# Last group's residual sum moved from the Pool engine to the Vector engine per batch half, with an earlier first comb replication on the Tensor engine

A Trainium2 kernel in raw Bass, reviewed for correctness before it was run.

## The reference

~~~python
import numpy as np
import jax
import jax.numpy as jnp
def _softmax(x, axis=-1):
    return jax.nn.softmax(x, axis=axis)
def _gelu(x):
    return jax.nn.gelu(x, approximate=True)
def _silu(x):
    return jax.nn.silu(x)
def _sigmoid(x):
    return jax.nn.sigmoid(x)
def _layernorm(x, axis=-1, eps=1e-05):
    m = jnp.mean(x, axis=axis, keepdims=True)
    v = jnp.var(x, axis=axis, keepdims=True)
    return (x - m) / jnp.sqrt(v + eps)
def _scatter_add(tgt, idx, src, axis=0):
    return tgt.at[idx].add(src)
def _segment_sum(src, seg, n):
    return jax.ops.segment_sum(src, seg, n)
kernel_name = 'mk_adj_ffn_d1_adj_r2_c25afa'
def setup_inputs(seed: int=0):
    np.random.seed(seed)
    _w = jnp.asarray
    def _rec_inputs():
        import jax
        import jax.numpy as jnp
        _gk = jax.random.key(seed)
        x = 7.22e-05 + 1 * jax.random.normal(jax.random.fold_in(_gk, 1), (16, 512, 128), jnp.float32)
        _a = jax.random.bernoulli(jax.random.fold_in(_gk, 2), 0.00390625, (512, 512))
        _a = jnp.logical_or(_a, jnp.swapaxes(_a, -1, -2))
        _a = jnp.logical_or(_a, jnp.eye(512, dtype=bool))
        _af = _a.astype(jnp.float32)
        _af = _af * jax.random.uniform(jax.random.fold_in(_gk, 3), (512, 512), jnp.float32, 0.05, 0.000976562)
        adj = _af
        return (x, adj)
    x, adj = _rec_inputs()
    def _L0_gnn_setup():
        import jax, jax.numpy as jnp
        import numpy as np
        N_STEPS = 8
        SPATIAL_SCALE = 1.0
        key = jax.random.key(seed)
        ks = jax.random.split(key, 6)
        B, N, D = (32, 512, 128)
        x = jax.random.normal(ks[0], (B, N, D), dtype=jnp.float32)
        adj_mx = jax.random.uniform(ks[1], (N, N), dtype=jnp.float32) / N
        alpha_train = jnp.ones((N,), dtype=jnp.float32)
        w = jnp.eye(D, dtype=jnp.float32) + 0.01 * jax.random.normal(ks[2], (D, D), dtype=jnp.float32)
        d = jax.random.uniform(ks[3], (D,), dtype=jnp.float32)
        fc_in_w = jax.random.normal(ks[4], (D, D), dtype=jnp.float32) * (1.0 / np.sqrt(D))
        fc_in_b = jnp.zeros((D,), dtype=jnp.float32)
        return {'x': x, 'adj_mx': adj_mx, 'alpha_train': alpha_train, 'w': w, 'd': d, 'fc_in_w': fc_in_w, 'fc_in_b': fc_in_b, 'vt': 0}
    _L0_gnn_all = _L0_gnn_setup()
    _L0_gnn_in = {k: v for k, v in _L0_gnn_all.items() if k in ('alpha_train', 'w', 'd', 'fc_in_w', 'fc_in_b')}
    del _L0_gnn_all
    def _L0_ffn_setup():
        import jax, jax.numpy as jnp
        import numpy as np
        NUM_EXPERTS = 8
        TOP_K = 2
        B, S, D = (8, 4096, 128)
        def _moe(tokens, router_w, w1, b1, w2, b2):
            N = tokens.shape[0]
            E = router_w.shape[0]
            logits = tokens.astype(jnp.float32) @ router_w.astype(jnp.float32).T
            probs = jax.nn.softmax(logits, axis=-1)
            rw, re = jax.lax.top_k(probs, TOP_K)
            if TOP_K > 1:
                rw = rw / jnp.maximum(rw.sum(-1, keepdims=True), 1e-12)
            rw = rw.astype(tokens.dtype)
            combine = jnp.zeros((N, E), tokens.dtype).at[jnp.arange(N)[:, None], re].set(rw)
            out = tokens
            for e in range(E):
                h = jax.nn.gelu(tokens @ w1[e] + b1[e], approximate=False)
                y = h @ w2[e] + b2[e]
                out = out + combine[:, e:e + 1] * y
            return out
        key = jax.random.key(seed)
        ks = jax.random.split(key, 4)
        scale = 1.0 / np.sqrt(D).astype(np.float32)
        return {'input_embeddings': jax.random.normal(ks[0], (B, S, D), jnp.float32), 'router_w': jax.random.normal(ks[1], (NUM_EXPERTS, D), jnp.float32) * scale, 'w1': jax.random.normal(ks[2], (NUM_EXPERTS, D, D), jnp.float32) * scale, 'b1': jnp.zeros((NUM_EXPERTS, D), jnp.float32), 'w2': jax.random.normal(ks[3], (NUM_EXPERTS, D, D), jnp.float32) * scale, 'b2': jnp.zeros((NUM_EXPERTS, D), jnp.float32)}
    _L0_ffn_all = _L0_ffn_setup()
    _L0_ffn_in = {k: v for k, v in _L0_ffn_all.items() if k in ('router_w', 'w1', 'b1', 'w2', 'b2')}
    del _L0_ffn_all
    return {'x': x, 'adj': adj, 'L0_gnn_alpha_train': _L0_gnn_in['alpha_train'], 'L0_gnn_w': _L0_gnn_in['w'], 'L0_gnn_d': _L0_gnn_in['d'], 'L0_gnn_fc_in_w': _L0_gnn_in['fc_in_w'], 'L0_gnn_fc_in_b': _L0_gnn_in['fc_in_b'], 'L0_ffn_router_w': _L0_ffn_in['router_w'], 'L0_ffn_w1': _L0_ffn_in['w1'], 'L0_ffn_b1': _L0_ffn_in['b1'], 'L0_ffn_w2': _L0_ffn_in['w2'], 'L0_ffn_b2': _L0_ffn_in['b2']}
def reference(x, adj, L0_gnn_alpha_train, L0_gnn_w, L0_gnn_d, L0_gnn_fc_in_w, L0_gnn_fc_in_b, L0_ffn_router_w, L0_ffn_w1, L0_ffn_b1, L0_ffn_w2, L0_ffn_b2):
    import jax
    import jax.numpy as jnp
    def _L0_gnn_ref(x, adj_mx, alpha_train, w, d, fc_in_w, fc_in_b, vt):
        import jax, jax.numpy as jnp
        import numpy as np
        N_STEPS = 8
        SPATIAL_SCALE = 1.0
        x0 = jax.lax.stop_gradient(x)
        h = jnp.einsum('bnd,ed->bne', x, fc_in_w) + fc_in_b
        alph = jax.nn.sigmoid(alpha_train)[:, None]
        d_clamped = jnp.clip(d, 0.0, 1.0)
        w_eff = w * d_clamped @ w.T
        dt = jnp.float32(SPATIAL_SCALE / N_STEPS)
        def euler_step(h, _):
            ax = jnp.einsum('nm,bmd->bnd', adj_mx, h)
            f = alph * 0.5 * (ax - h) + h @ w_eff - h + x0
            return (h + dt * f, None)
        h, _ = jax.lax.scan(euler_step, h, None, length=N_STEPS)
        return h
    def _L0_ffn_ref(input_embeddings, router_w, w1, b1, w2, b2):
        import jax, jax.numpy as jnp
        import numpy as np
        NUM_EXPERTS = 8
        TOP_K = 2
        B, S, D = (8, 4096, 128)
        def _moe(tokens, router_w, w1, b1, w2, b2):
            N = tokens.shape[0]
            E = router_w.shape[0]
            logits = tokens.astype(jnp.float32) @ router_w.astype(jnp.float32).T
            probs = jax.nn.softmax(logits, axis=-1)
            rw, re = jax.lax.top_k(probs, TOP_K)
            if TOP_K > 1:
                rw = rw / jnp.maximum(rw.sum(-1, keepdims=True), 1e-12)
            rw = rw.astype(tokens.dtype)
            combine = jnp.zeros((N, E), tokens.dtype).at[jnp.arange(N)[:, None], re].set(rw)
            out = tokens
            for e in range(E):
                h = jax.nn.gelu(tokens @ w1[e] + b1[e], approximate=False)
                y = h @ w2[e] + b2[e]
                out = out + combine[:, e:e + 1] * y
            return out
        b, s, d = input_embeddings.shape
        tokens = input_embeddings.reshape(b * s, d)
        return _moe(tokens, router_w, w1, b1, w2, b2).reshape(b, s, d)
    x = x + _L0_gnn_ref(_layernorm(x, axis=-1), adj, L0_gnn_alpha_train, L0_gnn_w, L0_gnn_d, L0_gnn_fc_in_w, L0_gnn_fc_in_b, 0)
    x = x + _L0_ffn_ref(_layernorm(x, axis=-1), L0_ffn_router_w, L0_ffn_w1, L0_ffn_b1, L0_ffn_w2, L0_ffn_b2)
    return x
_drawn_inputs = setup_inputs
def setup_inputs(seed=0):
    import zlib
    import numpy as np
    out = dict(_drawn_inputs(seed))
    spreads = {'L0_gnn_alpha_train': (1.0, 0.6),
     'L0_gnn_fc_in_b': (0.0, 0.1),
     'L0_ffn_b1': (0.0, 0.446),
     'L0_ffn_b2': (0.0, 0.307)}
    factors = {'adj': 3.03}
    for name, (base, spread) in spreads.items():
        noise = np.random.default_rng([zlib.crc32(name.encode()), seed]).standard_normal(out[name].shape)
        drawn = base * np.exp(spread * noise) if base else spread * noise
        out[name] = jnp.asarray(drawn.astype(out[name].dtype))
    for name, factor in factors.items():
        out[name] = (out[name] * factor).astype(out[name].dtype)
    return out
~~~

## The kernel before

This version passed the check below.

Parts that the change does not touch are left out, as marked.

~~~python
import concourse.bass as bass
from concourse import mybir
from contextlib import ExitStack
from math import comb as binomial
FP32 = mybir.dt.float32
F32R = mybir.dt.float32r
I32 = mybir.dt.int32
ALU = mybir.AluOpType
ACT = mybir.ActivationFunctionType
AX = mybir.AxisListType
P = 128
STEPS = 8
DT = 1.0 / STEPS
EPS = 1e-5
BABY = 3
LAG = 5
RING = 6
def build(nc, x, adj, alpha, w, d, fc_w, fc_b, router_w, w1, b1, w2, b2, comb_rows, x0_rows, z_rows, res_rows, out):
    B, N, D = x.shape
    E = router_w.shape[0]
    NT = N // P
    GB = 2
    GROUPS = B // GB
    T = NT * GB
    ITEMS = GB * E
    W = GB * D
    C = 2 * E
    R = 32
    H = N // 2
    K = STEPS + 1
    assert D == P and K == BABY * BABY and N == 512
    ctx = ExitStack()
    with ctx:
        def sb(name, shape, dt=FP32):
            return ctx.enter_context(nc.sbuf_tensor(name, shape, dt))
        def sem(name):
            return ctx.enter_context(nc.semaphore(name))
# ... lines 38 to 43 left out
        LT = sb("LT", [P, BABY, 2, NT, N], F32R)
        M = sb("M", [P, 2, BABY, BABY, D], F32R)
# ... lines 46 to 61 left out
        GT = sb("GT", [P, GB, BABY, 2, N], F32R)
        y1s = GT[:, 1].rearrange("p i s n -> p (i s n)")[:, 0:2 * T * D] \
            .rearrange("p (s t b c) -> p s t b c", s=2, t=NT, b=GB)
        Q = sb("Q", [P, BABY, NT, GB, D])
# ... lines 66 to 69 left out
        SK = scr[:, 0]
        crep = scr[:, 1]
        z = scr[:, 0, 0:T, :].rearrange("p (t b) c -> p t b c", b=GB)
        res = scr[:, 1, 0:T, :].rearrange("p (t b) c -> p t b c", b=GB)
        bn = sb("bn", [P, 2, T, 6])
        mv = sb("mv", [P, 2, 3, T])
# ... lines 76 to 112 left out
        bank = [ctx.enter_context(nc.psum_tensor(f"bank{i}", [P, 512], FP32)) for i in range(8)]
# ... lines 114 to 146 left out
        xq_ready = sem("xq_ready")
        h8_mm, x1_add = sem("h8_mm"), sem("x1_add")
        z_ready, res_ready = sem("z_ready"), sem("res_ready")
        zt_mm, zt_hi, zt_lo = sem("zt_mm"), sem("zt_hi"), sem("zt_lo")
        z_kept, zq_in, z_turned = sem("z_kept"), [sem(f"zq_in{b}") for b in range(GB)], sem("z_turned")
# ... lines 152 to 163 left out
        RT_OWN = 17
        MASKED = -3.0e38
        GT_BANK = [3, 2, 0, 1]
        Y1_BANK = [3, 2, 0, 1]
        H8_BANK = [4, 5, 6, 7]
        REP_ITEMS = [0, 2, 6, 8, 14]
        REP_BANK, REP_PE = [3, 7], 6
        Z_SCALE, Z_AT = 5, [8, 10]
        BY_PE = GROUPS - 2
        ROUTE_AT = [0, 1, 3, 4]
        UP_BANK, SUM_BANK = [4, 5, 6], [0, 1]
        X0_BANK, X0_SETUP = [0, 5], [6, 7]
        CREP_BANK, FR_BANK, V2_BANK = [1, 3, 2], [3, 0, 7], 3
        ZT_FIRST = [7, 6]
        ZT_BANK, OT_BANK, LG_BANK = [7, 3], [2, 0], 7
# ... lines 179 to 195 left out
        def _(sp):
# ... lines 197 to 217 left out
            def keep_res(h):
                sp.wait_ge(res_ready, h + 1)
                for b in range(GB):
                    sp.dma_start(res_rows[b].rearrange("(t p) c -> p t c", p=P), res[:, :, b, :]).then_inc(res_kept, 16)
            def blocks_of_res(h):
                sp.wait_ge(res_kept, 32 * h + 32)
# ... lines 224 to 256 left out
            def blocks_of_z(g):
                for b in range(GB):
                    sp.wait_ge(z_ready, GB * g + b + 1)
                    sp.dma_start(z_rows[b].rearrange("(t p) c -> p t c", p=P), z[:, :, b, :]).then_inc(z_kept, 16)
                sp.wait_ge(z_kept, 32 * g)
# ... lines 262 to 267 left out
            def expert_weights(h, g=None, more=False):
# ... lines 269 to 276 left out
                if more:
                    keep_x0(g + 1)
                if g is not None:
                    sp.wait_ge(q_ready, T * g + T)
                else:
                    sp.wait_ge(sc_ready, ITEMS * h)
                sp.wait_ge(comb_stored, 64 * h + 64)
                if g is not None:
                    replicate(h, 0, 2, 0, 0)
                    if more:
# ... lines 287 to 289 left out
                replicate(h, 2, 2, 0, 6)
                if g is not None:
                    sp.wait_ge(h8_mm, NT * g + NT)
                replicate(h, 3, 6, 1, 0)
# ... lines 294 to 300 left out
            next_x(2)
            with sp.Fori(1, GROUPS - 2) as g:
                expert_weights(g - 1, g, True)
                next_x(g + 2)
                blocks_of_z(g)
                store_blocks(g - 1)
            for g in range(GROUPS - 2, GROUPS):
                expert_weights(g - 1, g, g < GROUPS - 1)
                if g < GROUPS - 1:
                    blocks_of_z(g)
                    store_blocks(g - 1)
            expert_weights(GROUPS - 1)
            for h in range(GROUPS - 2, GROUPS):
                store(h)
            sp.wait_ge(out_stored, 1 + 128 * BY_PE + 32 * (GROUPS - BY_PE))
        @block.gpsimd
        def _(pool):
# ... lines 318 to 326 left out
            def variance(n, g):
# ... lines 328 to 330 left out
                nc.gpsimd.tensor_tensor(mv[:, n, 0:3:2, :].rearrange("p k t -> p t k"), bn[:, n, :, 1:3],
                                        bn[:, n, :, 4:6], ALU.add).then_inc(ln_sums[n], 1)
                pool.wait_ge(ln_sums[n], 3 * g + 1)
                nc.gpsimd.tensor_tensor(mv[:, n, 0, :], mv[:, n, 0, :], nhalf[:, :], ALU.mult)
                nc.gpsimd.tensor_scalar(mv[:, n, 2, :], mv[:, n, 2, :], 1.0 / D, EPS, ALU.mult, ALU.add)
                nc.gpsimd.tensor_scalar(ve[:, n, :], mv[:, n, 1, :], 0.25, None, ALU.mult).then_inc(ln_sums[n], 1)
                pool.wait_ge(ln_sums[n], 3 * g + 2)
                nc.gpsimd.tensor_tensor(mv[:, n, 1, :], mv[:, n, 1, :], ve[:, n, :], ALU.mult).then_inc(ln_sums[n], 1)
                pool.wait_ge(ln_sums[n], 3 * g + 3)
                nc.gpsimd.tensor_tensor(ve[:, n, :], mv[:, n, 1, :], mv[:, n, 2, :], ALU.add).then_inc(ln_ve[n], 1)
            def inverse_root(n, g):
                variance(n, g)
                pool.wait_ge(ln_ve[n], g + 1)
                nc.gpsimd.tensor_tensor(rstd[:, n, :], ve[:, n, :], nhalf[:, :], ALU.pow).then_inc(ln_rstd[n], 1)
                pool.wait_ge(ln_rstd[n], 2 * g + 1)
                nc.gpsimd.tensor_tensor(shift[:, n, :], mv[:, n, 0, :], rstd[:, n, :], ALU.mult).then_inc(ln_rstd[n], 1)
            def turned_out(h, b):
                pool.wait_ge(resq_in, 64 * h + 64)
                pool.wait_ge(y_turned, GB * h + b + 1)
                turned = outs[:, b, :, :].rearrange("p t c -> p (t c)")
                nc.gpsimd.tensor_tensor(turned, turned, resq[:, b, :], ALU.add).then_inc(out_add, 1)
            def residual(h):
                pool.wait_ge(z_ready, GB * h + GB)
                if isinstance(h, int) and h > BY_PE:
                    pool.wait_ge(out_add, 1 + GB * h)
                elif isinstance(h, int):
                    pool.wait_ge(res_kept, 32 * h)
                else:
                    pool.wait_ge(out_add, 1 + GB * h)
                nc.gpsimd.tensor_tensor(res, x1, z, ALU.add).then_inc(res_ready, 1)
            inverse_root(0, 0)
            def iteration(g, first=False, final=False):
                if not first:
                    residual(g - 1)
                if not final:
                    inverse_root(0, g + 1)
                inverse_root(1, g)
                if not first and not final:
                    for b in range(GB):
                        turned_out(g - 1, b)
            iteration(0, first=True)
            with pool.Fori(1, GROUPS - 1) as g:
                iteration(g)
            iteration(GROUPS - 1, final=True)
            residual(GROUPS - 1)
        @block.scalar
        def _(act):
            def high(dst, src):
                return nc.scalar.activation(dst, src, ACT.Copy)
            act.wait_ge(cols_ready, 1)
            nc.scalar.activation(node[:, 0, :], cols[:, A_COL:A_COL + NT], ACT.Exp, scale=-1.0).then_inc(sig_exp, 1)
            def scale_x0(g):
                act.wait_ge(ln_rstd[0], 2 * g + 2)
                for t in range(T):
                    last = nc.scalar.activation(x0[:, t // GB, t % GB, :], xn[:, t // GB, t % GB, :], ACT.Identity,
                                                bias=shift[:, 0, t:t + 1], scale=rstd[:, 0, t:t + 1])
                last.then_inc(x0_ready, 1)
            def high_x0(g):
                act.wait_ge(x0_ready, g + 1)
                for b in range(GB):
                    high(x0s[:, 0, :, b], x0[:, :, b]).then_inc(x0_hi, 1)
            def copy_x(g):
                act.wait_ge(x0_ready, g + 1)
                if not (isinstance(g, int) and g == 0):
                    act.wait_ge(xq_ready, g)
                high(xg[:, :, :, :], xn[:, :, :, :]).then_inc(xg_copied, 1)
            def high_x0t(g, banks=X0_BANK):
                for b in range(GB):
                    act.wait_ge(x0t_mm, GB * g + b + 1)
                    high(GT[:, b, 0, 0, :], bank[banks[b]][:, :]).then_inc(x0t_hi, 1)
            def high_turned(g):
                for b in range(GB):
                    act.wait_ge(x0_turned, GB * (g - 2) + b + 1)
                    high(GT[:, b, 0, 0, :], x0t[:, b, :]).then_inc(x0t_hi, 1)
            def high_gt(g, k, turn):
                act.wait_ge(gt_mm, 2 * GB * g + turn + 1)
                high(GT[:, k // 2, 1 + k % 2, 0, :], bank[GT_BANK[k]][:, :]).then_inc(gt_hi, 1)
            def high_lt(k, tiles=range(NT)):
# ... lines 409 to 457 left out
            def scale_z(g, b, t):
                if t == 0:
                    act.wait_ge(ln_rstd[1], 2 * g + 2)
                k = GB * t + b
                last = nc.scalar.activation(z[:, t, b, :], x1[:, t, b, :], ACT.Identity,
                                            bias=shift[:, 1, k:k + 1], scale=rstd[:, 1, k:k + 1])
                if t == NT - 1:
                    last.then_inc(z_ready, 1)
            def item_high(h, i):
                act.wait_ge(sc_ready, ITEMS * h + i + 1)
# ... lines 468 to 470 left out
            def experts(h, g=None, more=False):
                for i in range(ITEMS):
# ... lines 473 to 476 left out
                    nc.scalar.activation(hid[:, i % 2, :], bank[UP_BANK[i % 3]][:, :], ACT.Gelu,
                                         bias=cols[:, B1_COL + e:B1_COL + e + 1]).then_inc(gelu_done, 1)
                    if i == 1 and g is None:
                        copy_comb(h)
                    if i >= 1:
                        item_high(h, i - 1)
                    if Z_SCALE < i <= Z_SCALE + NT and g is not None:
                        scale_z(g, 1, i - Z_SCALE - 1)
                    if i - 1 in Z_AT and g is not None and not more:
                        high_z(1, Z_AT.index(i - 1))
                    if i == ITEMS - 4 and not more:
                        copy_sum(h, 0)
                item_high(h, ITEMS - 1)
                if more:
                    high_turned(g + 1)
                if g is not None and not more:
                    route_tanh(g)
                if not more:
# ... lines 495 to 498 left out
            def iteration(g, first=False, final=False):
# ... lines 500 to 515 left out
                if first:
# ... lines 517 to 521 left out
                    high_gt(g + 1, 2, 2)
                else:
                    experts(g - 1, g, not final)
                    if not final:
                        for k in range(3):
                            high_gt(g + 1, k, k)
            iteration(0, first=True)
            with act.Fori(1, GROUPS - 1) as g:
                iteration(g)
            iteration(GROUPS - 1, final=True)
            experts(GROUPS - 1)
        @block.vector
        def _(dve):
# ... lines 535 to 545 left out
            def normalise(n, dst, src, t):
                return v.tensor_scalar(dst[:, t // GB, t % GB, :], src[:, t // GB, t % GB, :],
                                       mv[:, n, 0, t:t + 1], rstd[:, n, t:t + 1], ALU.add, ALU.mult)
            def scale_first_x0():
                dve.wait_ge(ln_rstd[0], 1)
# ... lines 551 to 553 left out
            def scale_z(g, b, half):
                if b == 0 and half == 0:
                    dve.wait_ge(ln_rstd[1], 2 * g + 2)
                for t in (2 * half, 2 * half + 1):
                    last = normalise(1, z, x1, GB * t + b)
                if half == 1:
                    last.then_inc(z_ready, 1)
            own = [0]
            def step(ins):
# ... lines 563 to 593 left out
            dve.wait_ge(sig_exp, 1)
            step(v.tensor_scalar(node[:, 1, :], node[:, 0, :], 1.0, None, ALU.add))
            step(v.reciprocal(node[:, 2, :], node[:, 1, :]))
            v.tensor_scalar(node[:, 3, :], node[:, 2, :], DT * 0.5, None, ALU.mult).then_inc(node_ready, 1)
            step(v.tensor_scalar(node[:, 0, :], node[:, 2, :], -DT * 0.5, 1.0 - DT, ALU.mult, ALU.add))
            dve.wait_ge(pool_const, 1)
            def diagonal(t):
                dve.wait_ge(adj_scaled, t + 1)
                diag = Lnat[:, t, t * P:(t + 1) * P]
                v.scalar_tensor_tensor(out=diag, in0=ident[:, :], scalar=node[:, 0, t:t + 1],
                                       in1=diag, op0=ALU.mult, op1=ALU.add).then_inc(lnat_ready, 1)
            def low_natural(t):
                dve.wait_ge(lnat_hi, t + 1)
# ... lines 607 to 625 left out
            v.tensor_scalar(ident_dt, ident[:, :], DT, None, ALU.mult)
            v.tensor_scalar(ones[:, :], ident[:, :], 0.0, 1.0, ALU.mult, ALU.add).then_inc(ones_ready, 1)
            scale_first_x0()
            power_out(1, 2, 1, bank[3])
            low_lt(1, [1])
            for t in range(2):
                v.tensor_reduce(node[:, 4, t:t + 1], Lnat[:, t, :], AX.X, ALU.add)
            power_out(2, 3, 2, bank[3])
            for b in range(GB):
                low_x0(0, b)
            low_lt(1, [2])
            for t in range(2, NT):
                last = v.tensor_reduce(node[:, 4, t:t + 1], Lnat[:, t, :], AX.X, ALU.add)
            last.then_inc(lnat_summed, 1)
            power_out(3, 5, 4, bank[1])
            def sum_powers(i):
                for k in range(STEPS - i):
                    last = v.scalar_tensor_tensor(out=SK[:, k, :], in0=Rp[:, i - 1, :], scalar=DT * binomial(k + i, i),
                                                  in1=ident_dt if i == 1 else SK[:, k, :],
                                                  op0=ALU.mult, op1=ALU.add)
                step(last)
            def evacuate_crep(c):
# ... lines 648 to 665 left out
            both = ident[:, 0:2 * R].rearrange("p (k r) -> p k r", r=R)
            v.tensor_tensor(pick[:, :, :], both[:, :, 0:E], both[:, :, E:2 * E], ALU.add)
            v.tensor_reduce(quarters[:, :, :], ident[:, :].rearrange("p (b h r) -> p b h r", b=GB, r=R), AX.X, ALU.add)
            first = P - R
            v.tensor_scalar(rts[:, 0:first], ident[:, 0:first], 0.0, None, ALU.mult)
# ... lines 671 to 673 left out
            for c in range(BABY):
                dve.wait_ge(fr_mm, c + 1)
                for r in range(BABY):
                    k = STEPS - (BABY * c + r)
                    src = bank[FR_BANK[c]][:, r * D:(r + 1) * D]
                    if k == STEPS:
                        last = v.tensor_copy(SK[:, k, :], src)
                    else:
                        last = v.scalar_tensor_tensor(out=SK[:, k, :], in0=src, scalar=float(binomial(STEPS, k)),
                                                      in1=ident_dt if k == STEPS - 1 else SK[:, k, :],
                                                      op0=ALU.mult, op1=ALU.add)
                last.then_inc(m_sum, 1)
                if c == 0:
                    low_lt(2, [0])
                else:
                    low_gt(0, 2 * c - 1, 1 + c)
            for b in range(GB):
# ... lines 691 to 694 left out
            def bias_term(i):
                cj = crep.rearrange("p (j i) c -> p j i c", i=BABY)
                for t in range(NT):
                    last = v.scalar_tensor_tensor(out=bias[:, t], in0=cj[:, :, i, :], scalar=node[:, 3 + i, t:t + 1],
                                                  in1=cj[:, :, 0, :] if i == 1 else bias[:, t],
                                                  op0=ALU.mult, op1=ALU.add)
                step(last)
            dve.wait_ge(crep_ready, BABY)
# ... lines 703 to 707 left out
            dve.wait_ge(v2_read, 1)
            step(v.tensor_reduce(node[:, 5, :], v2_diag, AX.X, ALU.add))
            low_lt(2, [2])
            bias_term(2)
# ... lines 712 to 715 left out
            def split_b2():
# ... lines 717 to 719 left out
                step(v.tensor_copy(b2_top.bitcast(F32R), b2_raw[:, 0]))
                step(v.tensor_tensor(b2_top, b2_top, b2_high, ALU.add))
                for b in range(GB):
                    for half in range(2):
# ... lines 724 to 732 left out
            def route_start(h):
                dve.wait_ge(lg_mm, h + 1)
                routed(h, 1, v.transpose(lgT[:, :, :].rearrange("p t r -> p (t r)"), bank[LG_BANK][:, 0:H]))
                lg = lgT[:, :, 0:C].rearrange("p t (s e) -> p t e s", s=2)
                routed(h, 2, v.tensor_reduce(rt[:, 2], lg, AX.X, ALU.add))
                routed(h, 3, v.tensor_reduce(rm[:, 0, :], rt[:, 2], AX.X, ALU.max))
                routed(h, 4, v.tensor_tensor(rt[:, 0], rt[:, 2], per_token(0), ALU.subtract))
            def route_on(h, part):
                if part == 0:
# ... lines 742 to 745 left out
                    routed(h, 8, v.scalar_tensor_tensor(out=rt[:, 1], in0=rt[:, 3], scalar=MASKED, in1=rt[:, 0],
                                                        op0=ALU.mult, op1=ALU.add))
                    v.tensor_reduce(rm[:, 3, :], rt[:, 1], AX.X, ALU.max).then_inc(rt_pre, 1)
                elif part == 1:
                    dve.wait_ge(rt_pre, h + 1)
                    routed(h, 9, v.tensor_tensor(rt[:, 2], rt[:, 1], per_token(3), ALU.subtract))
                    routed(h, 10, v.scalar_tensor_tensor(out=rt[:, 5], in0=rt[:, 2], scalar=0.0, in1=rank[:, :, :],
                                                        op0=ALU.is_equal, op1=ALU.mult))
                    routed(h, 11, v.tensor_reduce(rm[:, 2, :], rt[:, 5], AX.X, ALU.max))
                    v.tensor_tensor(rt[:, 4], rt[:, 5], per_token(2), ALU.is_equal).then_inc(rt_own, 1)
                elif part == 2:
                    dve.wait_ge(rt_tanh, h + 1)
                    v.tensor_scalar(rm[:, 5, :], rm[:, 4, :], -0.5, 0.5, ALU.mult, ALU.add)
                    routed(h, 13, v.tensor_scalar(rm[:, 6, :], rm[:, 4, :], 0.5, 0.5, ALU.mult, ALU.add))
                    v.tensor_tensor(rt[:, 0], rt[:, 3], per_token(5), ALU.mult)
                    routed(h, 14, v.tensor_tensor(rt[:, 5], rt[:, 4], per_token(6), ALU.mult))
                else:
                    routed(h, 15, v.tensor_tensor(cc[:, :, 3, :], rt[:, 0], rt[:, 5], ALU.add))
                    routed(h, 16, v.tensor_copy(cc[:, :, 0:4:2, :].bitcast(F32R), twice(cc[:, :, 3, :])))
                    routed(h, 17, v.tensor_tensor(cc[:, :, 1, :], cc[:, :, 3, :], cc[:, :, 0, :], ALU.subtract))
                    if not (isinstance(h, int) and h == 0):
                        dve.wait_ge(comb_stored, 64 * h)
                        dve.wait_ge(ct_high, h)
                    v.transpose(comb_out[:, :], cc[:, :, :, :].rearrange("p t k e -> p (t k e)")).then_inc(comb_ready, 1)
            def low_z(g, b, banks=ZT_BANK):
                dve.wait_ge(zt_hi, GB * g + b + 1)
                last = banks is ZT_BANK
                low(zt_part(1, b, last), bank[banks[b]][:, :], zt_part(0, b, last)).then_inc(zt_lo, 1)
            def turn_z(g, b):
                dve.wait_ge(zq_in[b], 64 * g)
                v.transpose(zt[:, b, :], zq[:, b, :]).then_inc(z_turned, 1)
            def low_turned_z(g, b):
                dve.wait_ge(zt_hi, GB * g + b + 1)
                low(zt_part(1, b), zt[:, b, :], zt_part(0, b)).then_inc(zt_lo, 1)
            def add_out(h, b):
                dve.wait_ge(ot_mm, GB * (h - BY_PE) + b + 1)
                dve.wait_ge(res_ready, h + 1)
                dve.wait_ge(out_stored, 1 + 128 * BY_PE + 32 * (h - BY_PE))
                v.tensor_tensor(outs[:, b, :, :], bank[OT_BANK[b]][:, :].rearrange("p (t c) -> p t c", c=D),
                                res[:, :, b, :], ALU.add).then_inc(out_add, 1)
            def turn_y(h, b):
                dve.wait_ge(down_mm, ITEMS * h + E * (b + 1))
                dve.wait_ge(out_stored, 1 + 128 * h)
                v.transpose(outs[:, b, :, :].rearrange("p t c -> p (t c)"), bank[SUM_BANK[b]][:, :]).then_inc(y_turned, 1)
            def scale_item(h, i, by_pe):
                dve.wait_ge(gelu_done, ITEMS * h + i + 1)
                if by_pe:
                    dve.wait_ge(rep_mm, i + 1)
                elif i in REP_ITEMS:
                    dve.wait_ge(rep_in[REP_ITEMS.index(i)], 16 * h + 16)
                if i >= 3:
                    wait_low(dve, h, i - 3)
                v.tensor_tensor(scaled[:, i % 3, :], hid[:, i % 2, :], bank[REP_BANK[i % 2]][:, :] if by_pe else rep(i),
                                ALU.mult).then_inc(sc_ready, 1)
            def item_low(h, i):
                dve.wait_ge(sc_hi, ITEMS * h + i + 1)
                low(scs[:, i % RING, 1, :], scaled[:, i % 3, :], scs[:, i % RING, 0, :]).then_inc(sc_lo, 1)
            def experts(h, g=None, more=False):
                for i in range(ITEMS):
                    scale_item(h, i, g is None and i < REP_PE)
                    if i == 0 and g is None:
                        add_out(h - 1, 1)
                    if i >= 1:
                        item_low(h, i - 1)
                    if i == ITEMS - 2 and g is not None and not more:
                        route_start(g)
                    if i == ITEMS - 1 and g is not None and not more:
                        route_on(g, 0)
                    if Z_SCALE <= i < Z_SCALE + 2 and g is not None:
                        scale_z(g, 0, i - Z_SCALE)
                    if i - 1 in Z_AT and g is not None and not more:
                        low_z(g, Z_AT.index(i - 1))
                item_low(h, ITEMS - 1)
                if more:
                    for b in range(GB):
                        turn_z(g, b)
                    for b in range(GB):
                        low_turned(g + 1, b)
                    turn_y(h, 0)
                    for b in range(GB):
                        low_turned_z(g, b)
                    low_gt(g + 1, 0, 0)
                elif g is not None:
                    for part in range(1, 4):
                        route_on(g, part)
                if more:
                    turn_y(h, 1)
                else:
                    add_out(h, 0)
                    if g is None:
                        add_out(h, 1)
                if more:
                    low_gt(g + 1, 1, 1)
                    low_gt(g + 1, 2, 2)
                    route_start(g)
            def iteration(g, first=False, final=False):
                if not first and not final:
                    norm_x_stats(g + 1, 0)
                if not first:
                    low_gt(g, 3, 3)
                if not first and not final:
                    norm_x_stats(g + 1, 1)
                def low_y2(p):
                    dve.wait_ge(y2_hi, 2 * g + p + 1)
                    low(y2s[:, 1, 2 * p:2 * p + 2], Q[:, 2, 2 * p:2 * p + 2],
                        y2s[:, 0, 2 * p:2 * p + 2]).then_inc(y2_lo, 1)
                if not first:
                    dve.wait_ge(res_ready, g)
                for i in range(T):
                    b, t = q_tile(i)
                    dve.wait_ge(q_mm, T * g + i + 1)
                    src = bank[GT_BANK[i % 4]][:, 0:BABY * D].rearrange("p (j c) -> p j c", c=D)
                    v.tensor_tensor(Q[:, :, t, b, :], src, bias[:, t], ALU.add).then_inc(q_ready, 1)
                    if not first and i in ROUTE_AT:
                        route_on(g - 1, ROUTE_AT.index(i))
                    if first and i in (1, 3):
                        low_weights(i // 2)
                    if i == T - 3:
                        low_y2(0)
                    if not final and i == T - 2:
                        low_x0(g + 1, 0)
                low_y2(1)
                if not final:
                    low_x0(g + 1, 1)
                def low_y1(t):
                    dve.wait_ge(y1_hi, NT * g + t + 1)
                    low(y1s[:, 1, t], y1[:, t], y1s[:, 0, t]).then_inc(y1_lo, 1)
                for t in range(NT):
# ... lines 874 to 876 left out
                    v.tensor_tensor(y1[:, t], bank[Y1_BANK[t]][:, 0:W].rearrange("p (b c) -> p b c", c=D),
                                    Q[:, 1, t], ALU.add).then_inc(y1_add, 1)
                    if t >= 1:
                        low_y1(t - 1)
                low_y1(NT - 1)
                dve.wait_ge(xg_copied, g + 1)
                dve.wait_ge(q_ready, T * g + T)
                v.tensor_tensor(Q[:, 0], Q[:, 0], xg[:, :, :, :], ALU.add).then_inc(xq_ready, 1)
                if not first and not final:
                    for b in range(GB):
                        turn_x0(g + 1, b)
                def x1_stats(t):
                    dve.wait_ge(x1_add, NT * g + t + 1)
                    for b in range(GB):
                        ln_stats(1, g, x1, GB * t + b)
                dve.wait_ge(xq_ready, g + 1)
                if not first:
                    dve.wait_ge(ln_rstd[1], 2 * g)
                for t in range(NT):
                    dve.wait_ge(h8_mm, NT * g + t + 1)
                    v.tensor_tensor(x1[:, t], bank[H8_BANK[t]][:, 0:W].rearrange("p (b c) -> p b c", c=D),
                                    Q[:, 0, t], ALU.add).then_inc(x1_add, 1)
                    if t >= 1:
                        x1_stats(t - 1)
                x1_stats(NT - 1)
                if first:
# ... lines 903 to 913 left out
                    route_start(g)
                else:
                    experts(g - 1, g, not final)
            iteration(0, first=True)
            with dve.Fori(1, GROUPS - 1) as g:
                iteration(g)
            iteration(GROUPS - 1, final=True)
            experts(GROUPS - 1)
        @block.tensor
        def _(pe):
# ... lines 924 to 1033 left out
                            last = pe.matmul(bank[LG_BANK][:, 0:H], rts[:, first:first + P],
                                             zt_part(s, b, final)[:, half * H:(half + 1) * H],
                                             start=(b + half + s == 0), stop=(b + half + s == 3))
                last.then_inc(lg_mm, 1)
            def transpose_z(g, b, banks=ZT_BANK):
                pe.wait_ge(z_ready, GB * g + b + 1)
                for t in range(NT):
                    last = pe.transpose(bank[banks[b]][:, t * P:(t + 1) * P], z[:, t, b, :], ident[:, :])
                last.then_inc(zt_mm, 1)
            def transpose_out(h, b):
                pe.wait_ge(yt_copied, GB * (h - BY_PE) + b + 1)
                for t in range(NT):
                    last = pe.transpose(bank[OT_BANK[b]][:, t * P:(t + 1) * P], yT[:, t * P:(t + 1) * P], ident[:, :])
                last.then_inc(ot_mm, 1)
            def replicate(h, i):
                if i >= 2:
                    pe.wait_ge(sc_ready, ITEMS * h + i - 1)
                for half in range(2):
                    last = pe.matmul(bank[REP_BANK[i % 2]][:, half * H:(half + 1) * H],
                                     pick[:, half, i:i + 1].to_broadcast([P, P]), combT[:, :], start=True, stop=True)
                last.then_inc(rep_mm, 1)
            def experts(h, g=None, more=False):
                for s in range(ITEMS + LAG):
                    if s < ITEMS:
                        b, e = s // E, s % E
                        if s >= 3:
                            pe.wait_ge(gelu_done, ITEMS * h + s - 2)
                        elif g is not None:
                            pe.wait_ge(x1_add, NT * g + s + 1)
                        mm3(bank[UP_BANK[s % 3]][:, :], w1s[:, 0, e, :], w1s[:, 1, e, :],
                            zt_part(0, b, g is None), zt_part(1, b, g is None), True, True).then_inc(up_mm, 1)
                        if s == 1 and g is None:
                            transpose_out(h - 1, 1)
                        if s == 3 and g is None:
                            pe.wait_ge(ct_high, h + 1)
                            replicate(h, 0)
                        if 3 <= s < REP_PE + 2 and g is None:
                            replicate(h, s - 2)
                    i = s - LAG
                    if i >= 0:
                        b, e = i // E, i % E
                        pe.wait_ge(sc_hi, ITEMS * h + i + 1)
                        if i == 0 and g is None:
                            pe.wait_ge(out_add, 1 + GB * h)
                        for k in range(2):
                            pe.matmul(bank[SUM_BANK[b]][:, :], w2s[:, k, e, :], scs[:, i % RING, 0, :],
                                      start=(e == 0 and k == 0), stop=False)
                        if e == 0:
                            for half in range(2):
                                pe.matmul(bank[SUM_BANK[b]][:, half * H:(half + 1) * H], b2s[:, b, half, :], combT[:, :],
                                          start=False, stop=False)
                        wait_low(pe, h, i)
                        pe.matmul(bank[SUM_BANK[b]][:, :], w2s[:, 0, e, :], scs[:, i % RING, 1, :],
                                  start=False, stop=(e == E - 1)).then_inc(down_mm, 1)
                    if s in Z_AT and g is not None and not more:
                        transpose_z(g, Z_AT.index(s))
                    if s == ITEMS - 1 and not more:
                        transpose_out(h, 0)
                    if s == ITEMS - 2 and g is not None and not more:
                        logits(g, True)
                    if s >= ITEMS and more:
                        if s == ITEMS:
                            pe.wait_ge(x0_lo, GB * (g + 1) + GB)
                        if s < ITEMS + NT:
                            nodes_product_tile(0, s - ITEMS)
                if more:
                    nodes_product(1)
# ... lines 1101 to 1103 left out
                    pe.wait_ge(y_turned, GB * h + GB)
                elif g is None:
                    transpose_out(h, 1)
            def iteration(g, first=False, final=False):
                if not first:
                    nodes_product(3)
                else:
                    pe.wait_ge(m_lo, 1)
                    pe.wait_ge(v2_read, 1)
                for i in range(T):
                    b, t = q_tile(i)
                    if i in (0, 2):
                        pe.wait_ge(gt_lo, 2 * GB * g + (2 * GB if first else 2 * b + 2))
                        pe.wait_ge(x0t_lo, GB * g + b + 1)
                    if i >= 4:
# ... lines 1119 to 1135 left out
                if first:
                    pe.wait_ge(x0_ready, g + 2)
                    transpose_x0(0)
                    pe.wait_ge(x1_add, NT * g + 2)
                    transpose_x0(1)
                    pe.wait_ge(x0_lo, GB * (g + 2))
# ... lines 1142 to 1148 left out
                    logits(g)
                else:
                    experts(g - 1, g, not final)
            iteration(0, first=True)
            with pe.Fori(1, GROUPS - 1) as g:
                iteration(g)
            iteration(GROUPS - 1, final=True)
            experts(GROUPS - 1)
_INS = ['x', 'adj', 'L0_gnn_alpha_train', 'L0_gnn_w', 'L0_gnn_d', 'L0_gnn_fc_in_w', 'L0_gnn_fc_in_b',
        'L0_ffn_router_w', 'L0_ffn_w1', 'L0_ffn_b1', 'L0_ffn_w2', 'L0_ffn_b2']
def kernel(**inputs):
# ... lines 1160 to 1165 left out
    for name in _INS:
        a = _np.ascontiguousarray(inputs[name])
        arrays[f"in_{name}_dram"] = a
        args.append(nc.dram_tensor(f"in_{name}_dram", a.shape, _mybir.dt.from_np(a.dtype), kind="ExternalInput").ap())
    shape = arrays["in_x_dram"].shape
    E, (B, N) = inputs["L0_ffn_router_w"].shape[0], shape[0:2]
    args.append(nc.dram_tensor("comb_rows", (B // 2, 2, E, N), _mybir.dt.float32, kind="Internal").ap())
    args.append(nc.dram_tensor("x0_rows", (2, N, shape[2]), _mybir.dt.float32, kind="Internal").ap())
    args.append(nc.dram_tensor("z_rows", (2, N, shape[2]), _mybir.dt.float32, kind="Internal").ap())
    args.append(nc.dram_tensor("res_rows", (2, N, shape[2]), _mybir.dt.float32, kind="Internal").ap())
    args.append(nc.dram_tensor("out_0_dram", shape, _mybir.dt.float32, kind="ExternalOutput").ap())
# ... lines 1177 to 1180 left out
~~~

## The change

The tail of the kernel waited for Pool to build the last group's `res = x1 + z` in one piece, after both outputs of the group before had been added. The change lets the Vector engine build it in two halves with `last_residual`: half 0 as soon as the old half 0 has been consumed, half 1 just before its use. `add_out` then waits for the half it needs. The Tensor engine also issues the first `replicate` one step earlier, so that the first scaling of the last group can start sooner.

~~~diff
--- before.py
+++ after.py
@@ -371,9 +371,8 @@
             iteration(0, first=True)
             with pool.Fori(1, GROUPS - 1) as g:
                 iteration(g)
             iteration(GROUPS - 1, final=True)
-            residual(GROUPS - 1)
         @block.scalar
         def _(act):
             def high(dst, src):
                 return nc.scalar.activation(dst, src, ACT.Copy)
@@ -778,12 +777,16 @@
                 dve.wait_ge(zt_hi, GB * g + b + 1)
                 low(zt_part(1, b), zt[:, b, :], zt_part(0, b)).then_inc(zt_lo, 1)
             def add_out(h, b):
                 dve.wait_ge(ot_mm, GB * (h - BY_PE) + b + 1)
-                dve.wait_ge(res_ready, h + 1)
+                dve.wait_ge(res_ready, h + 1 + (b if h == GROUPS - 1 else 0))
                 dve.wait_ge(out_stored, 1 + 128 * BY_PE + 32 * (h - BY_PE))
                 v.tensor_tensor(outs[:, b, :, :], bank[OT_BANK[b]][:, :].rearrange("p (t c) -> p t c", c=D),
                                 res[:, :, b, :], ALU.add).then_inc(out_add, 1)
+            def last_residual(h, b):
+                dve.wait_ge(z_ready, GB * h + b + 1)
+                dve.wait_ge(x1_add, NT * h + NT)
+                v.tensor_tensor(res[:, :, b, :], x1[:, :, b, :], z[:, :, b, :], ALU.add).then_inc(res_ready, 1)
             def turn_y(h, b):
                 dve.wait_ge(down_mm, ITEMS * h + E * (b + 1))
                 dve.wait_ge(out_stored, 1 + 128 * h)
                 v.transpose(outs[:, b, :, :].rearrange("p t c -> p (t c)"), bank[SUM_BANK[b]][:, :]).then_inc(y_turned, 1)
@@ -832,9 +835,12 @@
                     turn_y(h, 1)
                 else:
                     add_out(h, 0)
                     if g is None:
+                        last_residual(h, 1)
                         add_out(h, 1)
+                    else:
+                        last_residual(g, 0)
                 if more:
                     low_gt(g + 1, 1, 1)
                     low_gt(g + 1, 2, 2)
                     route_start(g)
@@ -1063,9 +1069,9 @@
                         mm3(bank[UP_BANK[s % 3]][:, :], w1s[:, 0, e, :], w1s[:, 1, e, :],
                             zt_part(0, b, g is None), zt_part(1, b, g is None), True, True).then_inc(up_mm, 1)
                         if s == 1 and g is None:
                             transpose_out(h - 1, 1)
-                        if s == 3 and g is None:
+                        if s == 2 and g is None:
                             pe.wait_ge(ct_high, h + 1)
                             replicate(h, 0)
                         if 3 <= s < REP_PE + 2 and g is None:
                             replicate(h, s - 2)
~~~

## The check

The check is the build for the chip, then a run in the instruction-level simulator with its race detector on. The run must end, and the outputs must be finite and agree with the reference within bounds. The ways it can end:

A. it passes
B. a data race: two accesses to the same memory (SBUF, PSUM or DRAM) that nothing orders, a PSUM bank conflict among them
C. a semaphore race: a wait that different increments can meet, or an increment or clear that is not ordered with a wait and can change what the wait sees
D. deadlock or hang: instructions wait on each other for ever, whether the build finds the cycle, the simulator stops, or the run times out
E. NaN or inf turns up in an output or on the way
F. wrong values: finite, but they differ from the reference by more than the check allows
G. a read of memory that was never written or still holds another tile's data, or an access out of bounds
H. the build refuses the kernel: no space, an operand or instruction that the hardware rules do not allow, or a check of the builder such as low-precision accumulation
I. the chip stops the program with an error

## The review, before the run

Sizes: B=16, GB=2, GROUPS=8, BY_PE=6, NT=4, ITEMS=16. The new code runs only in `experts(6, 7, False)` and `experts(7)`, both outside the `Fori` loops. `h == GROUPS - 1` therefore compares Python integers.

**res_ready counts.** Pool now calls `residual(0..6)`, which gives 7. Vector adds 8 in `last_residual(7, 0)` and 9 in `last_residual(7, 1)`.
- `add_out(6, 0)` and `add_out(6, 1)` wait for 7; `add_out(7, 0)` waits for 8 and `add_out(7, 1)` for 9.
- Vector increments only after it has itself passed `dve.wait_ge(res_ready, g)` with g=7 and the wait for 7 in `add_out(6, 0)`. Its increments cannot stand in for one of Pool's.
- SP's `keep_res` waits come earlier in the count. No visible wait needs a Pool increment that is gone.

**res half 0.** Group 6's half is read by `add_out(6, 0)`. The next Vector instruction, `last_residual(7, 0)`, overwrites it. Its waits, `z_ready >= 15` and `x1_add >= 32`, are both old, so nothing waits for `add_out(6, 0)` to complete. This is a write after a read on one in-order engine. The later instruction's writes trail its own reads, which trail the earlier instruction's reads, so values are safe. The remaining question is whether the detector wants a semaphore here. `scale_item` does wait for its own engine's earlier `item_low` before reusing `scaled`. This place deserves the least trust.

**res half 1.** `add_out(6, 1)` reads it at i=0 of `experts(7)`, and `last_residual(7, 1)` writes it at the end. In between, PE waits `out_add >= 15`, which includes `add_out(6, 1)`. That leads to the down matmuls, `yt_copied`, `ot_mm` and `add_out(7, 0)`, so this half is fully ordered. Halves 0 and 1 are disjoint 128-column runs. SP already reads one half of `z` while ACT writes the other.

**Reads of x1 and z.** `z_ready` is raised by Vector for b=0 and by ACT for b=1.
- ACT's increment comes at i=9, after `item_high(8)`, which needs `scale_item(8)`. That follows Vector's `scale_z` at i=5 and 6, so 15 means half 0 and 16 means both.
- `x1_add` reaches 8·4=32. Nothing rewrites `x1` or `z` after group 7.
- The same-engine read of the fresh `res` is covered by the waits for 8 and 9.

**out_add and stores.** The total stays 1+12+2+2=17. `add_out(7, ·)` waits `out_stored >= 801`, which `store(6)` meets. Pool's removed wait for 15 guarded only its own write.

**Earlier replicate.** PE now blocks on `ct_high >= 8` at s=2, before the fourth up-projection.
- `copy_comb(7)` runs on ACT at i=1, after gelu 0 and 1. These need only up-projections 0 and 1, already issued.
- The comb values come from route part 3 on Vector, which precedes `add_out(6, 0)`. That needs the `transpose_out(6, 0)` issued at s=15 of the previous call. No cycle appears.
- Replications still go 0 to 5 in order, at s=2 to 7. `rep_mm >= i + 1` keeps its meaning.

**Banks 3 and 7.** `replicate(7, 0)` writes bank 3, last used by the z transpose of half 1.
- ACT's `high_z` and Vector's `low_z` readers both come before `ct_high` reaches 8: one by ACT program order, one through route part 3.
- Bank 7 held the logits, which `route_start` reads before the same chain; `replicate(7, 1)` follows the `ct_high` wait.
- `replicate(2)` onward still waits `sc_ready`. UP banks 4–6, SUM banks 0 and 1 and OT banks 2 and 0 do not meet bank 3.

**Shapes and numerics.** `res`, `x1` and `z` slices are all [P, NT, D], start at partition 0 and lie in SBUF. The sum is the same fp32 addition. The Vector engine page of the Trainium skill warns of stale same-engine reads after writes; here that direction is covered by semaphores.

Chances: A 0.77, B 0.12, C 0.02, D 0.04, E 0.01, F 0.02, G 0.01, H 0.01, I 0.00.

Forecast: A.

## The result

The version failed with a data race.

~~~text
RaceCondition: Single-core race (core 0)
WRITE(scr) without proper synchronization with prior op READ(scr) which is DVE instruction #977, but this WRITE is only synchronized with DVE instructions through #975.
Prior Instruction I-2005 : DVE TensorTensor wait:S[out_stored]>=769 out=[dt.float32@outs_set:[[1024, 128], [1, 512]]] in=[dt.float32@bank2_set:[[512, 128], [1, 512]], dt.float32@scr_set+1152:[[2304, 128], [256, 4], [1, 128]]] op=AluOpType.add  update:S[out_add]++1
Current Instruction I-2008 : DVE TensorTensor wait:S[x1_add]>=32 out=[dt.float32@scr_set+1152:[[2304, 128], [256, 4], [1, 128]]] in=[dt.float32@Q_set:[[3072, 128], [256, 4], [1, 128]], dt.float32@scr_set:[[2304, 128], [256, 4], [1, 128]]] op=AluOpType.add  update:S[res_ready]++1
~~~

## The repair

A later version passed the same check. Against the failing version:

~~~diff
--- before.py
+++ after.py
@@ -778,18 +778,19 @@
                 low(zt_part(1, b), zt[:, b, :], zt_part(0, b)).then_inc(zt_lo, 1)
             def add_out(h, b):
                 dve.wait_ge(ot_mm, GB * (h - BY_PE) + b + 1)
                 dve.wait_ge(res_ready, h + 1 + (b if h == GROUPS - 1 else 0))
                 dve.wait_ge(out_stored, 1 + 128 * BY_PE + 32 * (h - BY_PE))
                 v.tensor_tensor(outs[:, b, :, :], bank[OT_BANK[b]][:, :].rearrange("p (t c) -> p t c", c=D),
                                 res[:, :, b, :], ALU.add).then_inc(out_add, 1)
             def last_residual(h, b):
                 dve.wait_ge(z_ready, GB * h + b + 1)
+                dve.wait_ge(out_add, 1 + GB * (h - 1) + b + 1)
                 dve.wait_ge(x1_add, NT * h + NT)
                 v.tensor_tensor(res[:, :, b, :], x1[:, :, b, :], z[:, :, b, :], ALU.add).then_inc(res_ready, 1)
             def turn_y(h, b):
                 dve.wait_ge(down_mm, ITEMS * h + E * (b + 1))
                 dve.wait_ge(out_stored, 1 + 128 * h)
                 v.transpose(outs[:, b, :, :].rearrange("p t c -> p (t c)"), bank[SUM_BANK[b]][:, :]).then_inc(y_turned, 1)
             def scale_item(h, i, by_pe):
                 dve.wait_ge(gelu_done, ITEMS * h + i + 1)
                 if by_pe:
~~~

## Why

**The fault.** `res[:, :, 0, :]` gets a new writer, and no semaphore wait orders that writer after the previous reader. In `experts(6, 7, False)` the Vector engine runs these in a row:

- `add_out(h, 0)` with h=6, which reads `res[:, :, 0, :]`;
- `last_residual(g, 0)` with g=7, which writes `res[:, :, 0, :]`.

The tool's operands match this pair. I-2005 waits `out_stored>=769`, which is 1 + 128·6 + 32·0. It reads `bank2` (`OT_BANK[0]`) and `scr_set+1152`, and raises `out_add`. I-2008 waits `x1_add>=32`, which is 4·7 + 4, and writes the same `scr_set+1152` pattern. `scr` has 2304 elements per partition and `res` is its second half, so 1152 is the start of `res` for b=0.

`last_residual(7, 0)` waits for `z_ready` at 15 and `x1_add` at 32. Both counts come from instructions issued well before `add_out(6, 0)`. Passing them proves nothing about that read having completed. The detector did not take DVE program order as enough here. It therefore finds the write synchronized through #975 only, while the read is #977.

The old code had this order. Pool's `residual(7)` took the branch `h > BY_PE` and ran `pool.wait_ge(out_add, 1 + GB * h)`, a wait for 15, which covers both `add_out(6, 0)` and `add_out(6, 1)`. The change moved the write to another engine and left that wait behind.

**The repair.** The added line is `dve.wait_ge(out_add, 1 + GB * (h - 1) + b + 1)`.

For h=7, b=0 it waits for 14. By the kernel's own formulas, `out_add` stands at 1 + 2·6 = 13 after Pool's `turned_out` for groups 0 to 5. The leading 1 comes from a line left out. `add_out(6, 0)` makes it 14. `add_out(6, 1)` comes later in Vector order, so no other increment can supply the fourteenth. The write now waits for completion of the very read that was reported. This is a real ordering, not a silenced check, and the repaired version passed.

It cannot deadlock. Vector waits on its own earlier instruction, and `add_out(6, 0)` already needed `res_ready` at 7, which Pool raises after its last `turned_out`.

For b=1 the same line waits for 15. That half was already ordered by the printed code. In `experts(7)` PE passes `pe.wait_ge(out_add, 1 + GB * h)`, also 15, at s=5. It issues `transpose_out(7, 0)` at s=15, which raises `ot_mm`. `add_out(7, 0)` waits for that before `last_residual(7, 1)` is reached. That half alone, without the new wait, was not run.

**What the repair leaves in place.** The repaired version keeps the earlier `replicate(h, 0)` at s == 2, the per-half `res_ready` threshold in `add_out`, and the removal of Pool's last `residual`. It passes with all three.

**Not settled.** Which instruction #975 is, and by which wait the detector reached it, is not shown. The failing run reported this one race, so it says nothing of what would have come after it.

## On a chip

Not settled: no run on a chip is shown, and the checker's objection alone does not prove harm. The Trainium skill's page "VectorE: DVE Perf Modes" says the next Vector op normally starts once the pipe has emptied, though one that is not held starts earlier. Its measured stale cases are reads after writes, so it neither shows harm from this write after a read nor clears it.

## The review in hindsight

The review found the exact pair, wrote "nothing waits for `add_out(6, 0)` to complete", called it the place of least trust, and then chose A with B at 0.12.

The step that led the forecast astray is "This is a write after a read on one in-order engine... so values are safe." It answered whether the values would be right, while the check also runs a race detector. It left "whether the detector wants a semaphore here" open and forecast as if the answer were no.

The code leaned the other way. `scale_item` calls `wait_low(dve, h, i - 3)` before Vector writes again a `scaled` slot that Vector's own `item_low` had read, which the review itself cited.

The second slip is "Pool's removed wait for 15 guarded only its own write." That write is the one that moved, so half 0 of it needed that guard at the new place. Comparing the waits in `residual` with those in `last_residual` shows `out_add` missing.

The review's ordering of half 1 and its `res_ready` counts hold up. The repaired version passes with the earlier replication kept.

## What to carry to other kernels

When a write moves from one engine to another, list every wait the old writer had and account for each one at the new place, above all the wait for the buffer's last reader. Do not drop such a wait because reader and writer now share an engine: the race detector here did not accept Vector program order for a write after a read. A wait on a semaphore raised before the reader ran says nothing about the reader, so wait for the count that the reader itself raises.
